# A change to a kernel

A Trainium2 kernel in Tile for eight cores. Each change is traced through the code before it is run; then its result is given, and at the end why.

## The inputs

From the reference program:

~~~python
kernel_name = 'mk_adj_preln_d2_adj_r2_608ef7'
_drawn_inputs = setup_float32
def setup_float32(seed: int=0):
    np.random.seed(seed)
    _w = jnp.asarray
    def _rec_inputs():
        import jax
        import jax.numpy as jnp
        _gk = jax.random.key(0)
        x = -0.0002928 + 1 * jax.random.normal(jax.random.fold_in(_gk, 1), (4096, 256), jnp.float32)
        _a = jax.random.bernoulli(jax.random.fold_in(_gk, 2), 0.000976562, (4096, 4096))
        _a = jnp.logical_or(_a, jnp.swapaxes(_a, -1, -2))
        _a = jnp.logical_or(_a, jnp.eye(4096, dtype=bool))
        _af = _a.astype(jnp.float32)
        adj = _af
        return (x, adj)
    x, adj = _rec_inputs()
    def _L0_gnn_setup():
        import jax, jax.numpy as jnp
        import numpy as np
        N = 4096
        D = 256
        L = 2
        NEG_SLOPE = 0.01
        def _gat_layer(x, W, adj):
            proj = x @ W
            Wh, Ws = jnp.split(proj, 2, axis=-1)
            scores = Wh @ Ws.T
            a = jax.nn.softmax(scores, axis=-1) * adj
            out = a @ Wh
            out = out + x
            return jax.nn.leaky_relu(out, NEG_SLOPE)
        key = jax.random.key(0)
        k1, k2, k3 = jax.random.split(key, 3)
        inputs = jax.random.normal(k1, (N, D), dtype=jnp.float32)
        adj = jax.random.randint(k2, (N, N), 0, 2).astype(jnp.float32)
        W_stack = jax.random.normal(k3, (L, D, 2 * D), dtype=jnp.float32) * (1.0 / np.sqrt(D))
        return {'inputs': inputs, 'adj': adj, 'W_stack': W_stack}
    _L0_gnn_all = _L0_gnn_setup()
    _L0_gnn_in = {k: v for k, v in _L0_gnn_all.items() if k in ('W_stack',)}
    del _L0_gnn_all
    def _L1_gnn_setup():
        import jax, jax.numpy as jnp
        import numpy as np
        N = 4096
        IN_C = 256
        OUT_C = 256
        key = jax.random.key(0)
        k1, k2, k3 = jax.random.split(key, 3)
        adj_matrix = jax.random.uniform(k1, (N, N), dtype=jnp.float32)
        x = jax.random.uniform(k2, (N, IN_C), dtype=jnp.float32)
        weight = jax.random.uniform(k3, (IN_C, OUT_C), dtype=jnp.float32) / 4 - 0.125
        return {'x': x, 'adj_matrix': adj_matrix, 'weight': weight}
    _L1_gnn_all = _L1_gnn_setup()
    _L1_gnn_in = {k: v for k, v in _L1_gnn_all.items() if k in ('weight',)}
    del _L1_gnn_all
    return {'x': x, 'adj': adj, 'L0_gnn_W_stack': _L0_gnn_in['W_stack'], 'L1_gnn_weight': _L1_gnn_in['weight']}
def setup_float32(seed=0):
    import zlib
    import numpy as np
    out = dict(_drawn_inputs(seed))
    spreads = {}
    factors = {'L0_gnn_W_stack': 3.848}
    for name, (base, spread) in spreads.items():
        noise = np.random.default_rng([zlib.crc32(name.encode()), seed]).standard_normal(out[name].shape)
        drawn = base * np.exp(spread * noise) if base else spread * noise
        out[name] = jnp.asarray(drawn.astype(out[name].dtype))
    for name, factor in factors.items():
        out[name] = (out[name] * factor).astype(out[name].dtype)
    return out
def setup_inputs():
    return {k: jnp.asarray(v).astype(jnp.bfloat16) for k, v in setup_float32(0).items()}
~~~

## The kernel

This version passes the check below.

~~~python
from contextlib import ExitStack
import concourse.bass as bass
import concourse.tile as tile
from concourse import mybir
from concourse.libnrt import PhysicalAddress, get_dma_mask_from_physical, logical_to_physical_core_id
BF = mybir.dt.bfloat16
HF = mybir.dt.float16
F32 = mybir.dt.float32
U32 = mybir.dt.uint32
AF = mybir.ActivationFunctionType
ALU = mybir.AluOpType
AX = mybir.AxisListType
ET = mybir.EngineType
N, D, R, T = 4096, 256, 8, 4
P = 128
EPS = 1e-5
SLOPE = 0.01
def input_shard_spec():
    rows = (("core_a", "core_b", "hbm"), None)
    return {"x": rows, "adj": rows}
def kernel(tc, ins, outs):
    nc = tc.nc
    out = outs[0]
    with ExitStack() as es_:
        pool = lambda name, bufs: es_.enter_context(tc.sbuf_pool(name=name, bufs=bufs))
        pspool = lambda name, bufs: es_.enter_context(tc.psum_pool(name=name, bufs=bufs))
        const, keep, work, ework = pool("const", 1), pool("keep", 1), pool("work", 2), pool("ework", 3)
        adjp, small, snd_p, hTp = pool("adjp", 4), pool("small", 3), pool("snd_p", 4), pool("hTp", 4)
        ep = pool("ep", 4)
        ps_s, ps_t, ps_o = pspool("ps_s", 4), pspool("ps_t", 2), pspool("ps_o", 2)
        kh = [[keep.tile([P, R, D], HF, name=f"kh{l}_{c}") for c in range(T)] for l in range(2)]
        ks = [[keep.tile([P, R, D], HF, name=f"ks{l}_{c}") for c in range(T)] for l in range(2)]
        gg = [keep.tile([P, R, D], HF, name=f"gg{c}") for c in range(T)]
        og = [kh[0][c][:].bitcast(BF) for c in range(T)]
        cc = es_.enter_context(tc.collective(
            replica_groups=[list(range(R))], shared_outs=[a[:] for a in (*kh[0], *kh[1], *ks[0], *ks[1], *gg)], sems=24,
        ))
        es_.enter_context(tc.manual_schedule(engines={ET.PE, ET.DVE, ET.Activation, ET.Pool, ET.SP}))
        nc.scalar.preload_act_table_set("natural_log_exp_and_others")
        x0 = keep.tile([P, T, D], BF, name="x0")
        xv = ins["x"].rearrange("(q p e) d -> p q e d", p=P, e=2)
        nc.sync.dma_start(out=x0[:, 0, :], in_=xv[:, 0, 0, :])
        wst = [const.tile([P, 2, 512], BF, name=f"wst{l}") for l in range(2)]
        wv = ins["L0_gnn_W_stack"].rearrange("l (k p) e -> l p k e", p=P)
        nc.sync.dma_start(out=wst[0][:], in_=wv[0])
        nc.sync.dma_start(out=x0[:, 1, :], in_=xv[:, 0, 1, :])
        nc.sync.dma_start(out=x0[:, 2:T, :], in_=xv[:, 1, :, :])
        adj = [None] * T
        def rows_of(t):
            return ins["adj"].rearrange("(q p e) n -> q e p n", p=P, e=2)[t // 2, t % 2]
        def load_adj(t, q=None, h=None):
            q = q or nc.gpsimd
            if h != 1:
                adj[t] = adjp.tile([P, N], BF, name="adj")
            src = rows_of(t)
            if h is None:
                q.dma_start(out=adj[t][:], in_=src)
                return
            cut = lambda a: a.rearrange("p (r h f) -> p r h f", r=R, h=2)[:, :, h, :]
            q.dma_start(out=cut(adj[t][:]), in_=cut(src))
        load_adj(0, nc.sync)
        zw = nc.const_aps.tensor(1.0, [P, 512], BF)
        ident = const.tile([P, P], BF, name="ident")
        nc.gpsimd.memset(ident[:], 0.0)
        nc.gpsimd.affine_select(
            out=ident[:], in_=ident[:], compare_op=ALU.not_equal, fill=1.0, base=0,
            pattern=[[-1, P]], channel_multiplier=1,
        )
        identh = const.tile([P, P], HF, name="identh")
        nc.vector.tensor_copy(identh[:], ident[:])
        identf = const.tile([P, P], F32, name="identf")
        nc.vector.tensor_copy(identf[:], ident[:])
        eps_t = const.tile([P, 1], F32, name="eps_t")
        nc.vector.memset(eps_t[:], EPS)
        warm = ps_o.tile([P, 512], F32, name="o")
        def keep_warm(k, w=512):
            for _ in range(k):
                nc.tensor.matmul(warm[:, 0:w], zw[:, 0:P], zw[:, 0:w], start=True, stop=True)
        keep_warm(7)
        at = [[keep.tile([P, R // 2, P, 2], BF, name=f"at{t}_{c}")[:] for c in range(T)] for t in range(T)]
        plain = (0,)
        pair = [gg[2 + q][:].bitcast(BF) for q in range(2)]
        resid = [[keep.tile([P, D], HF, name=f"res{t}") for t in range(T)]] * 2
        xr = [keep.tile([P, D], F32, name=f"xr{t}") for t in range(T)]
        qt = [[keep.tile([P, 2, P], HF, name=f"qt{t}") for t in range(T)]] * 2
        yown = [keep.tile([P, D], HF, name=f"yown{t}") for t in range(T)]
        fo = [y[:].bitcast(BF) for y in yown]
        dinv = keep.tile([P, T], F32, name="dinv")
        ldinv = keep.tile([P, T], F32, name="ldinv")
        deg = keep.tile([P, T], F32, name="deg")
        rdinv = keep.tile([P, T], F32, name="rdinv")
        def bcast(dst, src, sem):
            dst = dst if isinstance(dst, bass.AP) else dst[:]
            src = src if isinstance(src, bass.AP) else src[:]
            inc = cc.remote_dma_broadcast_einops(dst, src, remote_sem=cc.sems[sem], repeat="R p f -> S p R f")
            cc.wait_inc(cc.sems[sem], inc, acquire=[dst])
        def proj_a(l, t, early=0):
            tp = {0: ps_t, 1: ps_s, 2: ps_o}[early].tile([P, 2, P], HF, name=("tp", "s", "o")[early])
            for k in range(2):
                nc.tensor.transpose(tp[:, k, :], resid[l][t][:, k * P:(k + 1) * P], identh[:])
            hT = hTp.tile([P, 2, P], HF, name="hT")
            if l:
                nc.scalar.activation(out=hT[:], in_=tp[:], func=AF.Copy)
            else:
                nc.vector.tensor_copy(hT[:], tp[:])
            return hT
        def send_wh(l, t, snd):
            bcast(kh[l][t], snd[:, 0:D], 16 + l * T + t)
        def proj_b(l, t, hT, early=False):
            if early:
                pw, pj = (ps_s.tile([P, D], F32, name="s")[:] for _ in range(2))
            else:
                both = (ps_t if l else ps_o).tile([P, 512], F32, name="tp" if l else "o")
                pw, pj = both[:, D:], both[:, 0:D]
            snd = snd_p.tile([P, 512], HF, name="snd")
            for m in range(2):
                for k in range(2):
                    nc.tensor.matmul(
                        pw[:, m * P:(m + 1) * P], wst[l][:, k, D + m * P:D + (m + 1) * P], hT[:, k, :],
                        start=k == 0, stop=k == 1,
                    )
            if early:
                nc.scalar.activation(out=snd[:, D:], in_=pw, func=AF.Copy)
                bcast(ks[l][t], snd[:, D:], l * T + t)
            for k in range(2):
                nc.tensor.matmul(pj, hT[:, k, :], wst[l][:, k, 0:D], start=k == 0, stop=k == 1)
            if not early:
                nc.scalar.activation(out=snd[:, D:], in_=pw, func=AF.Copy)
                bcast(ks[l][t], snd[:, D:], l * T + t)
            nc.scalar.activation(out=snd[:, 0:D], in_=pj, func=AF.Copy)
            if not early:
                send_wh(l, t, snd)
            return snd
        def proj_c(l, t, snd):
            tq = ps_o.tile([P, 2, P], HF, name="o")
            for k in range(2):
                nc.tensor.transpose(tq[:, k, :], snd[:, k * P:(k + 1) * P], identh[:])
            nc.vector.tensor_copy(qt[l][t][:], tq[:])
        def by_rank(a, t):
            flat = a.rearrange("p k i h -> p (k i h)")
            return flat.rearrange("p (k h i) -> p k h i", h=2, i=P) if t in plain else a.rearrange("p k i h -> p k h i")
        def adj_tr(t, c, dve=False):
            tp = ps_t.tile([P, R, P], BF, name="tp")
            for r in range(R):
                o = r * 512 + c // 2 * 256 + c % 2
                nc.tensor.transpose(tp[:, r, :], adj[t][:, o:o + 2 * P - 1:2], ident[:])
            if dve:
                nc.vector.tensor_copy(by_rank(at[t][c], t), tp[:].rearrange("p (k h) i -> p k h i", h=2))
            else:
                nc.scalar.activation(
                    out=by_rank(at[t][c], t), in_=tp[:].rearrange("p (k h) i -> p k h i", h=2), func=AF.Copy
                )
        mv = small.tile([P, T, 2], F32, name="mv0")
        lv = small.tile([P, T], F32, name="lv0")
        sc = small.tile([P, T], F32, name="sc0")
        cent = [work.tile([P, D], F32, name="f32p" if t % 2 else "f32w") for t in range(T)]
        def ln_bn(t):
            bst = small.tile([P, 6], F32, name="ln_st")
            nc.vector.bn_stats(out=bst[:], in_=x0[:, t, :])
            nc.vector.bn_aggr(out=mv[:, t, :], in_=bst[:])
        def ln_rstd(a, b):
            nc.scalar.activation(out=lv[:, a:b], in_=mv[:, a:b, 1], func=AF.Ln, bias=eps_t[:])
            nc.scalar.activation(out=sc[:, a:b], in_=lv[:, a:b], func=AF.Exp, scale=-0.5)
        def ln_cent(t):
            nc.vector.tensor_scalar(
                out=cent[t][:], in0=x0[:, t, :], scalar1=mv[:, t, 0:1], scalar2=0.0, op0=ALU.subtract, op1=ALU.max
            )
        def ln_mul(t):
            nc.vector.tensor_scalar(out=resid[0][t][:], in0=cent[t][:], scalar1=sc[:, t:t + 1], scalar2=None, op0=ALU.mult)
        snds = []
        ln_bn(0)
        ln_rstd(0, 1)
        ln_cent(0)
        ln_mul(0)
        keep_warm(2, P)
        ln_bn(1)
        ln_rstd(1, 2)
        hT = proj_a(0, 0, True)
        keep_warm(4, P)
        snds.append(proj_b(0, 0, hT, True))
        ln_cent(1)
        ln_bn(2)
        ln_mul(1)
        keep_warm(2, P)
        ln_rstd(2, 3)
        hT = proj_a(0, 1, True)
        ln_cent(2)
        ln_bn(3)
        ln_mul(2)
        keep_warm(2, P)
        snds.append(proj_b(0, 1, hT, True))
        ln_rstd(3, 4)
        send_wh(0, 0, snds[0])
        load_adj(1, h=0)
        send_wh(0, 1, snds[1])
        proj_c(0, 0, snds[0])
        da = [keep.tile([P, D], F32, name=f"da{t}") for t in range(T - 1)]
        djunk = const.tile([P, 16, 64], BF, name="djunk")
        degq = keep.tile([P, 2, 4], F32, name="degq")
        dspread = keep.tile([P, 2, 4, 32], HF, name="dspread")
        ones = const.tile([P, 1], HF, name="ones")
        nc.gpsimd.memset(ones[:], 1.0)
        fold = const.tile([P, 32], F32, name="fold")
        nc.vector.reduce_sum(fold[:], ident[:].rearrange("p (b j) -> p j b", j=32), axis=AX.X)
        def degree_pool(t, b):
            a = da[t]
            nc.gpsimd.tensor_tensor(
                out=a[:], in0=adj[t][:, 0:D] if b == 1 else a[:], in1=adj[t][:, b * D:(b + 1) * D], op=ALU.add
            )
        def load_blocks(t):
            adj[t] = adjp.tile([P, N], BF, name="adj")
            blk = adj[t][:].rearrange("p (k a j) -> p k a j", a=4, j=64)
            src = rows_of(t).rearrange("(a i) (k b j) -> a b i k j", a=4, b=4, j=64)
            nc.gpsimd.memset(blk[0:32, 0, 0, 0:2], 0.0)
            for b in range(4):
                for a in range(4):
                    nc.sync.dma_start(out=blk[b * 32:(b + 1) * 32, :, a, :], in_=src[a, b])
        def block_tr(t, q, h):
            rs = slice(h * 4, h * 4 + 4)
            blk = adj[t][:].bitcast(U32).rearrange("p (r q f) -> p q r f", r=R, q=2)
            nc.vector.transpose(pair[q][:, rs].bitcast(U32), blk[:, q, rs, :])
            if h:
                view = pair[q].rearrange("p r (i e) -> p r i e", e=2)
                for e in range(2):
                    nc.gpsimd.tensor_copy(
                        at[t][2 * q + e],
                        view[:, :, :, e].rearrange("p (k h) i -> p k i h", h=2),
                    )
        def degree_q(t, a):
            src = adj[t][:].rearrange("p (k a j) -> p k a j", a=4, j=64)[:, :, a, :]
            nc.scalar.activation(out=djunk[:], in_=src, func=AF.Copy, accum_out=degq[:, t - 2, a:a + 1])
        def degree_sum(t):
            nc.scalar.activation(
                out=djunk[:, 0:4, :], in_=da[t][:].rearrange("p (a j) -> p a j", j=64), func=AF.Copy,
                accum_out=deg[:, t:t + 1],
            )
        def dinv_of(src, a, b):
            d1 = small.tile([P, T], F32, name="d1")
            nc.scalar.activation(out=d1[:, a:b], in_=src, func=AF.Ln, bias=1.0)
            nc.scalar.activation(out=dinv[:, a:b], in_=d1[:, a:b], func=AF.Exp, scale=-0.5)
            nc.scalar.activation(out=ldinv[:, a:b], in_=d1[:, a:b], func=AF.Copy, scale=-0.5)
            nc.scalar.activation(out=rdinv[:, a:b], in_=d1[:, a:b], func=AF.Exp, scale=0.5)
        def degree_spread():
            nc.vector.reduce_sum(degq[:, 0, :], da[2][:].rearrange("p (a j) -> p a j", a=4), axis=AX.X)
            for k in range(2):
                nc.vector.tensor_tensor(
                    out=dspread[:, k], in0=fold[:].unsqueeze(1).to_broadcast([P, 4, 32]),
                    in1=degq[:, k, :].unsqueeze(2).to_broadcast([P, 4, 32]), op=ALU.mult,
                )
        def degree_fin():
            pd = ps_o.tile([P, 2], F32, name="o")
            for k in range(2):
                nc.tensor.matmul(
                    pd[:, k:k + 1], dspread[:, k].rearrange("p a j -> p (a j)"), ones[:], start=True, stop=True
                )
            nc.vector.tensor_copy(deg[:, 2:T], pd[:])
            dinv_of(deg[:, 2:T], 2, T)
        order = ((0, 0), (0, 1), (1, 0), (1, 1), (0, 2), (1, 2), (0, 3), (2, 0), (1, 3), (2, 1), (2, 2), (2, 3))
        order2 = ((0, 0), (1, 0), (0, 1), (1, 1), (0, 2), (2, 0), (0, 3), (1, 2), (2, 1), (1, 3), (2, 2), (2, 3))
        items = [(l, *a) for l in range(2) for a in (*(order, order2)[l], *((3, c) for c in range(T)))]
        where = {it: [j for j in items if j[:2] == it[:2]].index(it) for it in items}
        viadma = (19, 21)
        starts = [[m for m in range(2, 8 * T) if m - (4 if m in viadma else 2) == n] for n in range(8 * T)]
        area = dict(i=0)
        ahead = (18,)
        scratch = {items[n]: nc.dram_tensor(f"scr{n}", (4, P, D), HF) for n in viadma}
        late = ((1, T - 1),)
        direct = ((0, T - 1), (1, T - 1))
        st = {}
        def s_stage(l, t, c, mid=None, pre=None):
            s = [ps_s.tile([P, 512], F32, name="s") for _ in range(2)]
            if (l, t) not in st:
                st[l, t] = dict(nm=keep.tile([P, T], F32, name=f"nm{l}{t}"), ls=keep.tile([P, 2 * T], F32, name=f"ls{l}{t}"), obs=[])
            d = st[l, t]
            i = where[l, t, c]
            nm = d["nm"]
            hm = small.tile([P, 2], F32, name="hm")
            for h in range(2):
                for k in range(2):
                    nc.tensor.matmul(
                        s[h][:], qt[l][t][:, k, :],
                        ks[l][c][:, h::2, k * P:(k + 1) * P], start=k == 0, stop=k == 1,
                    )
                nc.vector.reduce_max(hm[:, h:h + 1], s[h][:], axis=AX.X, negate=True)
                if mid and h == 0:
                    mid()
            nc.vector.tensor_tensor(out=nm[:, i:i + 1], in0=hm[:, 0:1], in1=hm[:, 1:2], op=ALU.min)
            if pre:
                pre()
            e = ep.tile([P, R // 2, P, 2], HF, name="e")
            moved = (l, t, c) in scratch
            ev = e[:].rearrange("p k i h -> p (k i h)")
            for h in range(2):
                eo, ei = by_rank(e[:], t)[:, :, h], s[h][:].rearrange("p (k i) -> p k i", i=P)
                if moved:
                    eo = ev.rearrange("p (b k j h) -> p k b j h", b=4, k=4, h=2)[:, :, :, :, h]
                    ei = s[h][:].rearrange("p (k b j) -> p k b j", b=4, k=4)
                nc.scalar.activation(
                    out=eo, in_=ei, func=AF.Exp, bias=nm[:, i:i + 1], accum_out=d["ls"][:, h * T + i:h * T + i + 1]
                )
            if moved:
                scr = scratch[l, t, c]
                nc.sync.dma_start(out=scr.ap().rearrange("b p x -> p b x"), in_=ev.rearrange("p (b x) -> p b x", b=4))
                if "t" not in area:
                    area["t"] = adjp.tile([P, N], BF, name="adj")[:].bitcast(HF).rearrange("p (s x) -> p s x", s=4)
                blk = area["t"][:, area["i"] % 3]
                area["i"] += 1
                nc.sync.dma_start(out=blk, in_=scr.ap().rearrange("b (i a) x -> (b i) (a x)", a=4))
                return blk
            return e
        def t_tr(e, t):
            tp = ps_t.tile([P, R // 2, P, 2], HF, name="tp")
            if t in plain:
                for r in sorted(range(R), key=lambda r: r % 2):
                    nc.tensor.transpose(by_rank(tp[:], t)[:, r // 2, r % 2], by_rank(e[:], t)[:, r // 2, r % 2], identh[:])
                return tp
            for k in range(R // 2):
                nc.tensor.transpose(
                    tp[:, k].rearrange("p i h -> p (i h)").bitcast(F32),
                    e[:, k].rearrange("p i h -> p (i h)").bitcast(F32), identf[:],
                )
            return tp
        def t_blocks(n):
            tr = area["t"][:, 3]
            nc.vector.transpose(
                tr.bitcast(U32).rearrange("p (k i a) -> p k a i", k=4, a=4),
                es.pop(n).bitcast(U32).rearrange("p (a k j) -> p k a j", a=4, k=4),
            )
            pts[n] = t_mul(*items[n], tr.rearrange("p (k i h) -> p k i h", k=4, h=2))
        def t_mul(l, t, c, tp):
            pt = ework.tile([P, R // 2, P, 2], HF, name="pt")
            nc.vector.tensor_tensor(out=pt[:], in0=tp if isinstance(tp, bass.AP) else tp[:], in1=at[t][c], op=ALU.mult)
            return pt
        def o_stage(l, t, c, pt):
            o = ps_o.tile([P, D], F32, name="o")
            for r in range(R):
                nc.tensor.matmul(o[:], by_rank(pt[:], t)[:, r // 2, r % 2], kh[l][c][:, r, :], start=r == 0, stop=r == R - 1)
            obs = st[l, t]["obs"]
            if len(obs) < T - 1 or (l, t) not in direct:
                ob = work.tile([P, D], F32, name=f"ob{len(obs)}")
                i = len(obs)
                scaled = "wl" in st[l, t] and (l, t) not in late
                st[l, t].setdefault("scaled", set()).update([i] * scaled)
                nc.scalar.activation(
                    out=ob[:], in_=o[:], func=AF.Copy, scale=st[l, t]["wl"][:, i:i + 1] if scaled else 1.0
                )
                obs.append(ob)
                return None
            return o
        def weights_a(l, t):
            d = st[l, t]
            d["nmin"] = small.tile([P, 1], F32, name="nmin")
            nc.vector.tensor_reduce(out=d["nmin"][:], in_=d["nm"][:], axis=AX.X, op=ALU.min)
            d["w"] = small.tile([P, 2, T], F32, name="w")
            for h in range(2):
                nc.scalar.activation(out=d["w"][:, h, :], in_=d["nm"][:], func=AF.Exp, scale=-1.0, bias=d["nmin"][:])
        def weights_b(l, t):
            d = st[l, t]
            junk = small.tile([P, 2 * T], F32, name="junk")
            lt = small.tile([P, 1], F32, name="lt")
            nc.vector.scalar_tensor_tensor(
                out=junk[:], in0=d["w"][:].rearrange("p h c -> p (h c)"), scalar=1.0, in1=d["ls"][:],
                op0=ALU.mult, op1=ALU.mult, accum_out=lt[:],
            )
            rl = small.tile([P, 1], F32, name="rl")
            nc.vector.reciprocal(rl[:], lt[:])
            wl = small.tile([P, T], F32, name="wl")
            nc.vector.tensor_scalar(out=wl[:], in0=d["w"][:, 0, :], scalar1=rl[:], scalar2=None, op0=ALU.mult)
            d["wl"] = wl
            d["acc"] = resid[l][t]
        def partial(l, t, i):
            d = st[l, t]
            na = hTp.tile([P, D], F32, name="acc")
            if (l, t) in late:
                nc.vector.scalar_tensor_tensor(
                    out=na[:], in0=d["obs"][i][:], scalar=d["wl"][:, i:i + 1], in1=d["acc"][:], op0=ALU.mult, op1=ALU.add
                )
            else:
                ob = d["obs"][i]
                if i not in d["scaled"]:
                    nc.gpsimd.tensor_scalar(
                        out=ob[:], in0=ob[:], scalar1=d["wl"][:, i:i + 1], scalar2=0.0, op0=ALU.mult, op1=ALU.add
                    )
                nc.gpsimd.tensor_tensor(out=na[:], in0=ob[:], in1=d["acc"][:], op=ALU.add)
            d["acc"] = na
        def finish(l, t, o):
            d = st[l, t]
            if o is None:
                pre = d["acc"]
            else:
                pre = work.tile([P, D], F32, name="f32p")
                nc.vector.scalar_tensor_tensor(
                    out=pre[:], in0=o[:], scalar=d["wl"][:, T - 1:T], in1=d["acc"][:], op0=ALU.mult, op1=ALU.add
                )
            if l == 0:
                nc.vector.scalar_tensor_tensor(out=resid[1][t][:], in0=pre[:], scalar=SLOPE, in1=pre[:], op0=ALU.mult, op1=ALU.max)
            else:
                d["pre"] = pre
        def finish_x(t):
            pre = st[1, t]["pre"]
            xo = work.tile([P, D], F32, name="f32w")
            if t == T - 1:
                nc.vector.scalar_tensor_tensor(out=xo[:], in0=pre[:], scalar=SLOPE, in1=pre[:], op0=ALU.mult, op1=ALU.max)
                nc.vector.tensor_tensor(out=xr[t][:], in0=xo[:], in1=x0[:, t, :], op=ALU.add)
            else:
                nc.scalar.activation(out=xo[:], in_=pre[:], func=AF.Relu, scale=1.0 - SLOPE)
                nc.gpsimd.tensor_scalar(out=pre[:], in0=pre[:], scalar1=SLOPE, scalar2=0.0, op0=ALU.mult, op1=ALU.add)
                nc.gpsimd.tensor_tensor(out=pre[:], in0=pre[:], in1=x0[:, t, :], op=ALU.add)
                nc.gpsimd.tensor_tensor(out=xr[t][:], in0=xo[:], in1=pre[:], op=ALU.add)
        def finish_f(t):
            d = st[1, t]
            bst = small.tile([P, 6], F32, name="ln_st")
            nc.vector.bn_stats(out=bst[:], in_=xr[t][:])
            mv = small.tile([P, 2], F32, name="g_mv")
            nc.vector.bn_aggr(out=mv[:], in_=bst[:])
            lv = small.tile([P, 1], F32, name="g_lv")
            nc.scalar.activation(out=lv[:], in_=mv[:, 1:2], func=AF.Ln, bias=eps_t[:])
            sc = small.tile([P, 1], F32, name="g_sc")
            nc.scalar.activation(out=sc[:], in_=lv[:], func=AF.Exp, scale=-0.5, bias=ldinv[:, t:t + 1])
            cen = work.tile([P, D], F32, name="f32w")
            nc.vector.tensor_scalar(
                out=cen[:], in0=xr[t][:], scalar1=mv[:, 0:1], scalar2=0.0, op0=ALU.subtract, op1=ALU.max
            )
            d["g"] = (cen, sc)
        def finish_g(t):
            cen, sc = st[1, t]["g"]
            g = work.tile([P, D], HF, name="g")
            nc.scalar.activation(out=g[:], in_=cen[:], func=AF.Copy, scale=sc[:])
            return g
        def y_a(t, g):
            tp = (ps_t if t else ps_o).tile([P, 2, P], HF, name="tp" if t else "o")
            for k in range(2):
                nc.tensor.transpose(tp[:, k, :], g[:, k * P:(k + 1) * P], identh[:])
            gT = hTp.tile([P, 2, P], HF, name="hT")
            if t == 1:
                nc.scalar.activation(out=gT[:], in_=tp[:], func=AF.Copy)
            else:
                nc.vector.tensor_copy(gT[:], tp[:])
            return gT
        def y_b(t, gT):
            py = ps_t.tile([P, D], F32, name="tp")
            for k in range(2):
                nc.tensor.matmul(py[:], gT[:, k, :], wg[:, k, :], start=k == 0, stop=k == 1)
            nc.scalar.activation(out=yown[t][:], in_=py[:], func=AF.Copy)
            bcast(gg[t], yown[t], 8 + t)
        last_of = {(l, t): max(n for n, i in enumerate(items) if i[:2] == (l, t)) for l in range(2) for t in range(T)}
        zt = [None] * T
        def own_term(t):
            w = wide[:, t, :]
            nc.vector.scalar_tensor_tensor(
                out=w, in0=xr[t][:], scalar=rdinv[:, t:t + 1], in1=yown[t][:], op0=ALU.mult, op1=ALU.add
            )
            return w
        def own_split(t):
            w = own_term(t)
            parts = [wide[:, 4, :].bitcast(BF)[:, k * D:(k + 1) * D] for k in range(2)]
            nc.vector.tensor_copy(parts[0], w)
            nc.vector.tensor_tensor(out=parts[1], in0=w, in1=parts[0], op=ALU.subtract)
            return parts
        def z_own(t, parts):
            for p in parts:
                nc.tensor.matmul(zt[t][:], ident[:], p, start=False, stop=False)
        done = {}
        def z_part(t, c, first=False):
            done[t] = done.get(t, 0) + 1
            for r in range(R):
                nc.tensor.matmul(
                    zt[t][:], by_rank(at[t][c], t)[:, r // 2, r % 2], gg[c][:, r, :], start=first and r == 0, stop=done[t] == T and r == R - 1
                )
        def z_fin(t, w=None):
            zx = zt[t]
            if w is not None:
                zx = work.tile([P, D], F32, name="f32p")
                nc.vector.tensor_tensor(out=zx[:], in0=zt[t][:], in1=w, op=ALU.add)
            nc.vector.scalar_tensor_tensor(
                out=fo[t], in0=zx[:], scalar=dinv[:, t:t + 1], in1=xr[t][:], op0=ALU.mult, op1=ALU.max
            )
        es, pts = {}, {}
        tps = {}
        def t_first(n):
            tps[n] = t_tr(es.pop(n), items[n][1])
        def t_last(n):
            pts[n] = t_mul(*items[n], tps.pop(n))
        def t_step(n):
            t_first(n)
            t_last(n)
        def between(n):
            if n == 1:
                adj_tr(1, 1)
            if n >= 2:
                if n not in viadma and n not in ahead:
                    t_first(n)
                run_stages("a")
        NI = len(items)
        adj_tr(0, 0, True)
        adj_tr(0, 1)
        hT = proj_a(0, 2, 2)
        es[0] = s_stage(*items[0], mid=lambda: proj_c(0, 1, snds[1]), pre=lambda: snds.append(proj_b(0, 2, hT)))
        ln_cent(3)
        ln_mul(3)
        es[1] = s_stage(*items[1], pre=lambda: adj_tr(0, 2))
        hT = proj_a(0, 3, 2)
        t_step(0)
        aq = [None, None, None, (0, 3), (1, 2), (1, 3)]
        dq = [(t, b) for t in (0, 1, 2) for b in range(1, N // D)]
        stages = []
        def run_stages(only=""):
            ready = [a for a in stages if not only or a[0] == only]
            stages[:] = [a for a in stages if only and a[0] != only]
            for kind, t_, arg in ready:
                if kind[0] == "w":
                    stages.append((kind[1:], t_, arg))
                elif kind == "l":
                    l_, t_ = t_
                    finish(l_, t_, None)
                    if l_:
                        finish_x(t_)
                    stages.append((("wa", "wwwf" if t_ == 0 else "wwwz")[l_], t_, None))
                elif kind == "a":
                    stages.append(("wb" if only else "b", t_, proj_a(1, t_)))
                elif kind == "b":
                    stages.append(("wc", t_, proj_b(1, t_, arg)))
                elif kind == "c":
                    proj_c(1, t_, arg)
                elif kind == "z":
                    continue
                elif kind == "f":
                    stages.append(("g", t_, finish_f(t_)))
                elif kind == "g":
                    stages.append(("wwwya", t_, finish_g(t_)))
                elif kind == "ya":
                    stages.append(("yb", t_, y_a(t_, arg)))
                else:
                    y_b(t_, arg)
        ends = {last_of[k]: k for k in last_of}
        for n in range(NI - 2):
            lt_prev, lt_cur, lt_next = ends.get(n - 1), ends.get(n), ends.get(n + 1)
            run_stages()
            if lt_next:
                weights_a(*lt_next)
            if lt_cur:
                weights_b(*lt_cur)
                partial(*lt_cur, 0)
                partial(*lt_cur, 1)
            if n < 2:
                if n == 1:
                    t_step(1)
                    o_stage(*items[0], pts.pop(0))
                    adj_tr(1, 0, True)
            if n in ahead:
                t_step(n)
            if not starts[n]:
                between(n)
            for i, m in enumerate(starts[n]):
                es[m] = s_stage(*items[m], pre=None if i else lambda: between(n))
            if n in viadma:
                t_blocks(n)
            if n >= 2 and n not in viadma and n not in ahead:
                t_last(n)
            run_stages()
            if n >= 2:
                o = o_stage(*items[n - 1], pts.pop(n - 1))
                if lt_cur:
                    partial(*lt_cur, T - 2)
                if o is not None:
                    finish(*lt_prev, o)
                    stages.append(("wa", lt_prev[1], None))
                elif lt_prev:
                    partial(*lt_prev, T - 1)
                    stages.append(("wl", lt_prev, None))
            if n == 0:
                snds.append(proj_b(0, 3, hT))
            if n == 1:
                load_adj(1, h=1)
                load_blocks(2)
                nc.gpsimd.dma_start(out=wst[1][:], in_=wv[1])
                wg = const.tile([P, 2, D], BF, name="wg")
                nc.gpsimd.dma_start(out=wg[:], in_=ins["L1_gnn_weight"].rearrange("(k p) e -> p k e", p=P))
                load_blocks(3)
            if n in (2, 3):
                proj_c(0, n, snds[n])
            if 1 < n < len(aq) and aq[n]:
                adj_tr(*aq[n], n % 2 == 0)
            for _ in range({6: 0, 7: 1, 8: 0, 9: 0, 10: 0, 11: 1, 12: 0, 14: 2}.get(n, 3)):
                if dq and n >= 2:
                    degree_pool(*dq.pop(0))
            for b in ((0, 1), (2,), (3,), (4,), (5,), (6,), (7,))[n - 6] if 6 <= n < 13 else ():
                block_tr(2 + b // 4, b // 2 % 2, b % 2)
            if n in (14, 17, 19, 21):
                degree_q(3, (14, 17, 19, 21).index(n))
            if n in (18, 20):
                degree_sum((n - 18) // 2)
            if n == 25:
                degree_spread()
            if n == 26:
                degree_fin()
            if n == 22:
                dinv_of(deg[:, 0:2], 0, 2)
        l3 = (1, T - 1)
        weights_a(*l3)
        t_step(NI - 2)
        finish_f(1)
        o_stage(*items[NI - 3], pts.pop(NI - 3))
        t_step(NI - 1)
        g1 = finish_g(1)
        weights_b(*l3)
        partial(*l3, 0)
        partial(*l3, 1)
        o_stage(*items[NI - 2], pts.pop(NI - 2))
        partial(*l3, 2)
        gT1 = y_a(1, g1)
        o = o_stage(*items[NI - 1], pts.pop(NI - 1))
        finish(*l3, o)
        finish_x(3)
        y_b(1, gT1)
        zt[0] = ps_s.tile([P, D], F32, name="s")
        z_part(0, 0, True)
        finish_f(3)
        for t in (1, 2, 3):
            zt[t] = ps_s.tile([P, D], F32, name="s")
        z_part(1, 0, True)
        g3 = finish_g(3)
        finish_f(2)
        z_part(2, 0, True)
        z_part(3, 0, True)
        gT3 = y_a(3, g3)
        g2 = finish_g(2)
        z_part(0, 1)
        y_b(3, gT3)
        gT2 = y_a(2, g2)
        z_part(1, 1)
        y_b(2, gT2)
        z_part(2, 1)
        z_part(3, 1)
        wide = adjp.tile([P, N], BF, name="adj")[:].bitcast(F32).rearrange("p (k d) -> p k d", d=D)
        own = own_split(3)
        ow = [own_term(t) for t in range(3)]
        z_part(0, 3)
        z_part(0, 2)
        z_fin(0, ow[0])
        z_own(3, own)
        z_part(1, 2)
        z_part(1, 3)
        z_fin(1, ow[1])
        z_part(2, 2)
        z_part(2, 3)
        z_fin(2, ow[2])
        z_part(3, 2)
        z_part(3, 3)
        z_fin(3)
        ov = out.rearrange("(r q p e) d -> q e p r d", r=R, p=P, e=2)
        for arm in tc.SwitchCoreId([ET.Pool, ET.SP], n=128):
            me = arm.logical % R
            home = arm.logical - me
            phys = [logical_to_physical_core_id(home + r, arm.node_id_4) for r in range(R)]
            masks = [get_dma_mask_from_physical(p, phys[0]) for p in phys]
            to = PhysicalAddress.from_phys(phys[0])
            if me:
                for t in range(T):
                    cc.remote_dma(
                        og[t][:, me, :], fo[t], remote_sem=cc.sems[12 + t],
                        pid=to.pnc, routing_id=to.rid, dma_engine_mask=masks[me],
                    )
                continue
            for t in (0, 1, 2):
                nc.sync.dma_start(out=ov[t // 2, t % 2, :, 0, :], in_=fo[t])
                if t == 2:
                    nc.sync.dma_start(out=ov[1, 1, :, 0, :], in_=fo[3])
                for u in ((t,), (t,), (2, 3))[t]:
                    cc.wait_inc(cc.sems[12 + u], sum(m.bit_count() for m in masks[1:]), acquire=[og[u][:, 1:, :]])
                    nc.sync.dma_start(out=ov[u // 2, u % 2, :, 1:, :], in_=og[u][:, 1:, :])
~~~

## The check

Each version is built for the chip and then run in the instruction-level simulator with its race detector on. The run must end, and the outputs must be finite and agree with the reference within bounds. A version can fail by a data race, a semaphore race, a deadlock, NaN or inf, wrong values, a read of memory that it has not written, or a refusal by the build. The simulator fills memory that was never written with NaN and refuses most reads of bytes that still belong to an earlier tile. Tile gives a tile its slot at its first write; tiles of one tag take their slots in the order in which the code first writes them, while other ready work may be reordered; a deadlock over slots is found when the kernel is built.

## Change 1, to the kernel above

~~~diff
--- before.py
+++ after.py
@@ -256,7 +256,7 @@
             nc.vector.tensor_copy(deg[:, 2:T], pd[:])
             dinv_of(deg[:, 2:T], 2, T)
         order = ((0, 0), (0, 1), (1, 0), (1, 1), (0, 2), (1, 2), (0, 3), (2, 0), (1, 3), (2, 1), (2, 2), (2, 3))
-        order2 = ((0, 0), (1, 0), (0, 1), (1, 1), (0, 2), (2, 0), (0, 3), (1, 2), (2, 1), (1, 3), (2, 2), (2, 3))
+        order2 = ((0, 0), (1, 0), (0, 1), (1, 1), (0, 2), (2, 0), (1, 2), (0, 3), (2, 1), (1, 3), (2, 2), (2, 3))
         items = [(l, *a) for l in range(2) for a in (*(order, order2)[l], *((3, c) for c in range(T)))]
         where = {it: [j for j in items if j[:2] == it[:2]].index(it) for it in items}
         viadma = (19, 21)
~~~

### Trace

1. The diff has one hunk. In `order2`, positions 6 and 7 swap: item 22 becomes (1,1,2) and item 23 becomes (1,0,3). This touches `items`, `where`, `last_of`, `ends`, the tags `ob0` to `ob3`, and the timing of `stages`. No shapes or semaphore numbers change.

2. Numbering of layer 1: 16 (0,0), 17 (1,0), 18 (0,1), 19 (1,1), 20 (0,2), 21 (2,0), 22 (1,2), 23 (0,3), 24 (2,1), 25 (1,3), 26 (2,2), 27 (2,3), 28 to 31 (3,c). The entries of `viadma = (19, 21)` remain (1,1) and (2,0), and `ahead = (18,)` remains (0,1). The layouts chosen by `plain` and `moved` are therefore unchanged.

3. `where` is counted within one (l,t). Rows 0 and 1 still see c = 0,1,2,3 in order, so the columns of `nm` and `ls` stay the same. `last_of[(1,0)]` moves from 22 to 23. The values for (1,1), (1,2) and (1,3) stay 25, 27 and 31.

4. Does every `ob` slot survive? `work` has 2 buffers per tag. The first three `ob0` tiles of layer 1 are written for (1,0) at n=17, for (1,1) at n=18 and for (1,2) at n=22, the last by `o_stage(*items[n - 1], ...)` for item 21. The third tile needs the first released, and `partial(*lt_cur, 0)` for (1,0) now stands at n=23 instead of n=22. The ACT copy at n=22 thus waits for Pool work written later.

5. Is that a cycle? The Pool partial needs `wl` from `weights_b` on DVE at n=23. That needs `w` from `weights_a` at the top of n=22 and `ls` from the exponentials of item 23, issued at n=21. Both precede the blocked copy on ACT. DVE work from `t_last(22)` to `weights_b` needs nothing that ACT does after the copy. Pool holds only `degree_pool` in front. Per-engine order thus shows a stall and no cycle, though how strictly the builder orders work here is not printed.

6. `partial(1,0,2)` at n=23 reads obs[2], made at n=21 from item 20. Item 23's output is evacuated at n=24 with `scaled` true, and `partial(*lt_prev, T - 1)` follows. The arithmetic holds.

7. Does the row's later chain still fit the loop? It starts with `stages.append(("wl", lt_prev, None))`, formerly at n=23 and now at n=24. Each trip has two full `run_stages()` calls, top and end; `run_stages("a")` handles only kinds starting with "a". Each full call strips one leading "w".

8. The old timeline: n=24 top gives "l", and end runs `finish` and `finish_x(0)` and appends "wwwf". n=25 leaves "wf". n=26 top gives "f", and end runs `finish_f(0)`. n=27 top runs `finish_g(0)` and appends "wwwya"; end gives "wwya". n=28 gives "wya" then "ya". n=29 top runs `y_a(0)`, and end runs `y_b(0)`. The loop is `range(NI - 2)` with NI=32, so n=29 is its last trip: the chain fitted with no call to spare.

9. The new timeline is one trip later: "l" at n=25 top, `finish` at n=25 end, "wf" after n=26, "f" at n=27 top, `finish_f(0)` at n=27 end, `finish_g(0)` at n=28 top, "wwya" at n=28 end, "wya" at n=29 top, "ya" at n=29 end. The loop then ends with ("ya", 0, g) still in the list.

10. Does the tail drain it? After the loop come explicit `y_a(1, g1)`, `y_b(1, gT1)`, and the same for 3 and 2. No `run_stages()` follows, and no `y_a(0` or `y_b(0` is written there. So `nc.scalar.activation(out=yown[t][:], ...)` and `bcast(gg[t], yown[t], 8 + t)` never execute for t=0.

11. Who else writes those bytes? `pair` aliases `gg[2]` and `gg[3]` only; `gg[0]` has no other writer. `yown[0]` is written otherwise only through `fo[0]` in `z_fin`. Yet `z_part(0, 0, True)` multiplies with `gg[c][:, r, :]` at c=0, and `own_term(0)` reads `yown[0]` before `z_fin(0, ...)`. No wait on semaphore 8 stands elsewhere, so nothing hangs for the missing broadcast.

12. The row (1,1) and (1,2) chains keep their old trips, so `finish_f(1)` and `finish_f(2)` find their inputs.

13. Ranking: the missing projection and broadcast of row tile 0 is certain on every schedule. The first consequence is a read of `gg[0]` that nothing wrote, with NaN as its downstream form. The `ob0` stall is a lesser risk of a build-time deadlock. The forecast is a failure by reading unwritten memory.

Verdict before the run: it reads memory that it has not written, or goes out of bounds (chance of passing: 3 in 100).

### Result

The version read memory that it had not written, or went out of bounds.

~~~text
concourse.bass_interp.WorkerFailure: Worker process crashed during simulation: 1 (exit code 1), 2 (exit code 1), 3 (exit code 1), 4 (exit code 1), 5 (exit code 1), 6 (exit code 1), 7 (exit code 1), 8 (exit code 1)
Worker 1 raised RuntimeError: Attempt to read data for sbuf tensor gg0_146 (id: 22) accessed memory that's uninitialized
(The other workers' errors are in this exception's `raised`, and on stderr.)
~~~

## Trying a fix

Steps 9 and 10 found this. The message's `gg0` is `gg[0]`, whose broadcast in `y_b(0, ...)` is never issued. A repair can recover one trip, which is two full `run_stages()` calls; dropping two waits before `finish_f(0)` returns every later stage to its old trip.

~~~diff
--- before.py
+++ after.py
@@ -516,5 +516,5 @@
                     if l_:
                         finish_x(t_)
-                    stages.append((("wa", "wwwf" if t_ == 0 else "wwwz")[l_], t_, None))
+                    stages.append((("wa", "wf" if t_ == 0 else "wwwz")[l_], t_, None))
                 elif kind == "a":
                     stages.append(("wb" if only else "b", t_, proj_a(1, t_)))
~~~

`finish` runs at the end of n=25, "f" is ready at the top of n=26, and `finish_f(0)` runs at its end. `y_a(0)` and `y_b(0)` then fit in n=29, so `gg[0]` is written. Only the gap after `finish_x(0)` shrinks, and its data dependencies remain tracked. The `ob0` wait from step 4 remains, but the failing version already got through the build with it. A hidden race is a small risk. Chance of passing: 92 in 100.

The patched version passed the check.

The run confirms that row tile 0's chain reaches `y_b` inside the loop; the patched version was not run on a chip. The patch cures the fault and keeps the new `order2`. It gives up two `run_stages()` calls of spacing between `finish_x(0)` and `finish_f(0)`. Calls to `run_stages()` after the loop, before `z_part(0, 0, True)`, are another place to mend; no run tested them.

## Why change 1 failed

The deciding rule is in the code: an entry left in `stages` emits no instructions, and nothing drains the list after `range(NI - 2)`. Before the change the same countdown reached `y_b` exactly at the second call of n=29, the last call of the loop, and that alone protected these lines. A chip would be harmed too, since the code multiplies whatever bytes `gg[0]` holds.

The trace in hindsight. The forecast was right. Step 9 decided it, with steps 10 and 11.

Step 5 left open whether the `ob0` stall could become a cycle while building. The failing version reached simulation, so it was built. The patched version keeps the same `order2`, and so the same slot wait, and it passed; the wait is no deadlock.

Step 11 also named the read of `yown[0]` in `own_term(0)`. That comes later than `z_part(0, 0, True)` on the page and was not the reported read. The patched version issues `y_b` for t=0, which writes `yown[0]` first.

To carry over. When a change moves the last item of a row in a software pipeline stepped by loop trips, count the row's remaining stage calls to the final trip and check whether anything drains the list after the loop.
